# A change to a kernel

A Trainium2 kernel in Tile for eight cores. Each change is traced through the code before it is run; then its result is given, and at the end why.

## The inputs

From the reference program:

~~~python
kernel_name = 'mk_decoder_preln_d1_seqx_r8_2789e7'
~~~

The reference program's inputs, by name, type and shape, before any split over the cores:

~~~text
x: bfloat16 [32, 56, 128]
ctx_1024: bfloat16 [32, 1500, 128]
L0_attn_Wq: bfloat16 [128, 128]
L0_attn_Wk: bfloat16 [128, 128]
L0_attn_Wv: bfloat16 [128, 128]
L0_attn_Wo: bfloat16 [128, 128]
L0_xattn_wq: bfloat16 [128, 128]
L0_xattn_bq: bfloat16 [128]
L0_xattn_wk: bfloat16 [128, 128]
L0_xattn_bk: bfloat16 [128]
L0_xattn_wv: bfloat16 [128, 128]
L0_xattn_bv: bfloat16 [128]
L0_xattn_wo: bfloat16 [128, 128]
L0_xattn_bo: bfloat16 [128]
L0_ffn_w_router: bfloat16 [8, 128]
L0_ffn_w_gate: bfloat16 [256, 128]
L0_ffn_w_down: bfloat16 [8, 128, 256]
~~~

## The kernel

This version passes the check below.

~~~python
import numpy as np
import ml_dtypes
import concourse.bass as bass
from concourse import mybir
F32 = mybir.dt.float32
BF16 = mybir.dt.bfloat16
F16 = mybir.dt.float16
ALU = mybir.AluOpType
AF = mybir.ActivationFunctionType
AX = mybir.AxisListType
ENG = mybir.EngineType
D = 128
H = 16
T = 56
S = 1500
NB = 4
KT = 12
GAMMA = 256.0
EPS = 1e-5
CAP = 280.0
TAIL = 160
SHIFT = 7.0
W4 = 2 * H * T
CH = [(i * 512, min(512, S - i * 512)) for i in range(3)]
def input_shard_spec():
    ax = ("core_a", "core_b", "hbm")
    return {"x": (ax, None, None), "ctx_1024": (ax, None, None)}
def _xpos(length):
    base = (np.arange(0, 8, 2, dtype=np.float32) + np.float32(3.2)) / np.float32(11.2)
    min_pos = -length // 2
    max_pos = length + min_pos
    power = np.arange(min_pos, max_pos, dtype=np.float32) / np.float32(128)
    scale = base[None, :].astype(np.float64) ** power[:, None].astype(np.float64)
    inv_freq = 1.0 / 10000.0 ** (np.arange(4, dtype=np.float64) / 4)
    ang = np.arange(length, dtype=np.float64)[:, None] * inv_freq[None, :]
    return np.sin(ang), np.cos(ang), scale
def _tables():
    p = np.arange(128)
    pair = (p % 8) // 2
    sin, cos, scale = _xpos(S)
    kc = (cos / scale).T[pair] / GAMMA
    ks = (sin / scale).T[pair] / GAMMA
    ktab = np.stack([kc, ks], axis=1).astype(np.float32)
    sin, cos, scale = _xpos(T)
    f = GAMMA * 8.0 ** -0.5
    qc = (cos * scale).T[pair] * f
    qs = (sin * scale).T[pair] * f
    m4 = ((p[:, None] // 8) % 4 == np.arange(4)[None, :]).astype(np.float64)
    qtab = np.stack([np.stack([qc, qs], axis=1), np.stack([qs, -qc], axis=1)], axis=1).astype(np.float32)
    eye = np.eye(128)
    rot = np.zeros((128, 128))
    for i in range(64):
        rot[2 * i, 2 * i + 1] = -1.0
        rot[2 * i + 1, 2 * i] = 1.0
    tri = (p[:, None] <= p[None, :]).astype(np.float64)
    cneg = np.where((p % 64)[:, None] <= np.arange(T)[None, :], 0.0, -30000.0)
    cneg = np.tile(cneg, (1, 4))
    bfc = np.concatenate([eye, rot.T, tri, np.ones((128, 128)), cneg, m4], axis=1).astype(ml_dtypes.bfloat16)
    m32 = np.stack([p % 32 == 0, p % 32 == 1], axis=1).astype(np.float32)
    valid = ((p % 64) < 56).astype(np.float32)[:, None]
    m4s = m4 / np.sqrt(8.0)
    odd = (p // 8) % 2
    hsel = np.stack([odd == 0, odd == 1], axis=1).astype(np.float32)
    sh = np.full((128, 1), -SHIFT)
    t = p % T
    rlim = np.where(t == 0, 1e7, 3.3e5 / (t + 1))[:, None]
    ffc = np.concatenate([eye, m32, valid, m4s, hsel, sh, rlim], axis=1).astype(np.float32)
    rank = np.zeros((8, 8), np.float32)
    for r in range(8):
        rank[r, :r] = 1.0
    return ktab, qtab, bfc, ffc, rank
def kernel(tc, ins, outs):
    nc = tc.nc
    x, ctx, out = ins["x"], ins["ctx_1024"], outs[0]
    ktab_d, qtab_d, bfc_d, ffc_d, rank_d = [
        nc.inline_tensor(a, name="const_%d" % i) for i, a in enumerate(_tables())
    ]
    with (
        tc.sbuf_pool(name="const", bufs=1) as cp,
        tc.sbuf_pool(name="work", bufs=2) as wp,
        tc.psum_pool(name="psum", bufs=1) as pp,
    ):
        def small():
            return pp.tile([128, 512], F32, name="mm", tag="mm", bufs=1)
        def obank():
            return pp.tile([128, 512], F32, name="ob", tag="ob", bufs=1)
        nc.scalar.preload_act_table_set("natural_log_exp_and_others")
        xt = cp.tile([128, 2, D], BF16, name="xt")
        epsc = cp.tile([128, 1], F32, name="epsc")
        xf = x.rearrange("b t d -> (b t) d")
        nc.vector.memset(epsc[:], EPS)
        nc.vector.memset(xt[96:128, 1, :], 0.0)
        wn = cp.tile([128, 8, D], BF16, name="wn")
        names = ["L0_attn_Wq", "L0_attn_Wk", "L0_attn_Wv", "L0_attn_Wo", "L0_xattn_wq", "L0_xattn_wk", "L0_xattn_wv", "L0_xattn_wo"]
        bfc = cp.tile([128, 516 + 4 * T], BF16, name="bfc")
        ffc = cp.tile([128, 139], F32, name="ffc")
        ctxT = cp.tile([128, NB * S], BF16, name="ctxT")
        cflat = ctx.rearrange("b s d -> (b s) d")
        cuts = [0, 1504, 3008, 4512, 6000]
        ktab = cp.tile([128, 2, S], F32, name="ktab")
        qtab = cp.tile([128, 2, 2, T], F32, name="qtab")
        bcol = cp.tile([128, 4], BF16, name="bcol")
        nc.vector.memset(bcol[:, 3:4], 0.0)
        brow = cp.tile([1, D], BF16, name="brow")
        wrn = cp.tile([8, D], BF16, name="wrn")
        wgT = cp.tile([128, 256], BF16, name="wgT")
        wdT = [cp.tile([128, 8 * D], BF16, name="wdT%d" % c) for c in range(2)]
        rankw = cp.tile([128, 8], F32, name="rankw")
        def ctx_load(i):
            nc.sync.dma_start_transpose(out=ctxT[:, cuts[i]:cuts[i + 1]], in_=cflat[cuts[i]:cuts[i + 1], :])
        with tc.manual_schedule(engines={ENG.SP, ENG.Pool}):
            nc.sync.dma_start(out=xt[0:64, 0, :], in_=xf[0:64, :])
            nc.scalar.dma_start(out=xt[64:128, 0, :], in_=xf[56:120, :])
            nc.scalar.dma_start(out=bfc[:, 0:256], in_=bfc_d[:, 0:256])
            nc.sync.dma_start(out=bfc[:, 256:], in_=bfc_d[:, 256:])
            for i in (0, 1, 2, 5):
                nc.gpsimd.dma_start(out=wn[:, i, :], in_=ins[names[i]][:, :])
            nc.gpsimd.dma_start(out=bcol[:, 1:2], in_=ins["L0_xattn_bk"].rearrange("(p o) -> p o", o=1))
            nc.scalar.dma_start(out=ffc[:], in_=ffc_d[:, :])
            nc.scalar.dma_start(out=xt[0:64, 1, :], in_=xf[112:176, :])
            ctx_load(0)
            nc.sync.dma_start(out=xt[64:120, 1, :], in_=xf[168:224, :])
            nc.sync.dma_start(out=ktab[:, :, 1024:S], in_=ktab_d[:, :, 1024:S])
            for i in (6, 3, 7, 4):
                nc.gpsimd.dma_start(out=wn[:, i, :], in_=ins[names[i]][:, :])
            nc.gpsimd.dma_start(out=bcol[:, 0:1], in_=ins["L0_xattn_bq"].rearrange("(p o) -> p o", o=1))
            nc.gpsimd.dma_start(out=bcol[:, 2:3], in_=ins["L0_xattn_bv"].rearrange("(p o) -> p o", o=1))
            nc.gpsimd.dma_start(out=brow[:], in_=ins["L0_xattn_bo"].rearrange("(o p) -> o p", o=1))
            nc.sync.dma_start(out=ktab[:, :, 0:512], in_=ktab_d[:, :, 0:512])
            nc.sync.dma_start(out=qtab[:], in_=qtab_d[:, :, :, :])
            ctx_load(1)
            nc.sync.dma_start(out=ktab[:, :, 512:1024], in_=ktab_d[:, :, 512:1024])
            ctx_load(2)
            ctx_load(3)
            nc.sync.dma_start(out=wrn[:], in_=ins["L0_ffn_w_router"][:, :])
            nc.sync.dma_start_transpose(out=wgT[:], in_=ins["L0_ffn_w_gate"][:, :])
            wdf = ins["L0_ffn_w_down"].rearrange("e d h -> (e d) h")
            for c in range(2):
                nc.sync.dma_start_transpose(out=wdT[c][:], in_=wdf[:, c * 128:(c + 1) * 128])
            pid = nc.sync.partition_id()
            nc.sync.dma_start(out=rankw[:], in_=rank_d[bass.ds(pid, 1), :].broadcast_to((128, 8)))
        e32 = ffc[:, 0:128]
        m32 = ffc[:, 128:130]
        valid = ffc[:, 130:131]
        m4s = ffc[:, 131:135]
        hsel = ffc[:, 135:137]
        shift = ffc[:, 137:138]
        rlim = ffc[0:112, 138:139]
        ebf = bfc[:, 0:128]
        erot = bfc[:, 0:256]
        rotT = bfc[:, 128:256]
        tri = bfc[:, 256:384]
        ones = bfc[:, 384:512]
        cneg = bfc[:, 512:736]
        m4b = bfc[:, 736:740]
        wT = cp.tile([128, 3, D], BF16, name="wT")
        wos = [[cp.tile([128, D], BF16, name="wos%d%d" % (w, h)) for h in range(2)] for w in range(2)]
        xw = cp.tile([128, 2, D], BF16, name="xw")
        wkT = cp.tile([128, D], BF16, name="wkT")
        wvT = cp.tile([128, D], BF16, name="wvT")
        woT = cp.tile([128, D], BF16, name="woT")
        biasq = cp.tile([128, 2], F32, name="biasq")
        biask = cp.tile([128, 2], F32, name="biask")
        bvb = cp.tile([128, D], BF16, name="bvb")
        cbias = cp.tile([128, D], F32, name="cbias")
        kT = [[cp.tile([128, S], F16, name="kT%d_%d" % (b, j)) for j in range(2)] for b in range(NB)]
        vaug = [cp.tile([128, KT, 8, 17], F16, name="vaug%d" % b) for b in range(NB)]
        vself = [cp.tile([128, 8, 17], F16, name="vself%d" % i) for i in range(2)]
        NPT = 5
        HW = W4 // 2
        PT = [[cp.tile([128, HW + 16], BF16, name="pt%d_%d" % (i, h)) for h in range(2)] for i in range(NPT)]
        PS = [[cp.tile([128, HW // 2 + 16], F16, name="ps%d_%d" % (i, h)) for h in range(2)] for i in range(2)]
        mx = [cp.tile([112, 4, 32], BF16, name="mx%d" % i) for i in range(2)]
        M2 = [cp.tile([128, 2, 112], BF16, name="m2_%d" % i) for i in range(2)]
        qbd = [cp.tile([128, 2, 4, T], F16, name="qbd%d" % b) for b in range(NB)]
        AT = [cp.tile([128, 2, 128], F16, name="at%d" % i) for i in range(2)]
        xres = cp.tile([128, 2, D], F32, name="xres")
        rself = cp.tile([112, NB, 8], F32, name="rself")
        rx = cp.tile([112, NB, 8], F32, name="rx")
        for t in vself:
            nc.vector.memset(t[:, :, 16:17], 1.0)
        for t in PS:
            for h in range(2):
                nc.vector.memset(t[h][:, HW // 2:], 0.0)
        for t in PT:
            for h in range(2):
                nc.vector.memset(t[h][:, HW:], 0.0)
        for t in AT:
            nc.vector.memset(t[:], 0.0)
        for t in mx:
            nc.vector.memset(t[:], 0.0)
        for t in vaug:
            nc.vector.memset(t[:, :, :, 16:17], 1.0)
        def ln_stats(src, nm):
            st = wp.tile([128, 6], F32, name="st" + nm)
            mv = wp.tile([128, 2], F32, name="mv" + nm)
            rs = wp.tile([128, 1], F32, name="rs" + nm)
            nc.vector.bn_stats(st[:], src)
            nc.vector.bn_aggr(mv[:], st[:])
            nc.scalar.activation(rs[:], mv[:, 1:2], AF.Ln, bias=epsc[:])
            nc.scalar.activation(rs[:], rs[:], AF.Exp, scale=-0.5)
            return mv, rs
        def ln_apply(src, dst, mr):
            nc.vector.tensor_scalar(dst, src, mr[0][:, 0:1], mr[1][:], ALU.subtract, ALU.mult)
        def layernorm(src, dst, nm):
            ln_apply(src, dst, ln_stats(src, nm))
        def fin_norm(ob, n, rec, nm, A=None):
            op = ob[:, 0:136 * n].rearrange("p (n a c) -> p n a c", n=n, a=8)
            nc.vector.reciprocal(rec, op[0:112, :, :, 16])
            if A is None:
                A = wp.tile([112, n, 128], F16, name="A" + nm)[:]
            nc.vector.tensor_tensor(
                A.rearrange("p n (a c) -> p n a c", a=8),
                op[0:112, :, :, 0:16],
                rec.unsqueeze(3).broadcast_to((112, n, 8, 16)),
                ALU.mult,
            )
            return A
        def self_norm(op2, i):
            op = op2[:, :, 0:136].rearrange("p n (a c) -> p n a c", a=8)
            rec = rself[:, 2 * i:2 * i + 2, :]
            nc.vector.reciprocal(rec, op[0:112, :, :, 16])
            A = wp.tile([112, 2, 128], F16, name="As")
            nc.vector.tensor_tensor(
                A[:].rearrange("p n (a c) -> p n a c", a=8),
                op[0:112, :, :, 0:16],
                rec.unsqueeze(3).broadcast_to((112, 2, 8, 16)),
                ALU.mult,
            )
            return A
        def fin_tr(ob, A, n, at):
            tp = ob[:, 272:272 + 112 * n]
            for i in range(n):
                nc.tensor.matmul(tp[:, 112 * i:112 * (i + 1)], lhsT=A[:, i, :], rhs=ebf[0:112, 0:112], start=True, stop=True)
            nc.vector.tensor_copy(at[:, 0:n, 0:112], tp.rearrange("p (n c) -> p n c", n=n))
        def fin_wo(ob, n, at, w, b0):
            for i in range(n):
                po = 64 * ((b0 + i) % 2)
                for h2 in range(2):
                    nc.tensor.matmul(ob[po:po + 64, 0:128], lhsT=at[:, i, 56 * h2:56 * h2 + 64], rhs=wos[w][h2][:], start=(h2 == 0), stop=(h2 == 1))
        made = set()
        def kproj_chunk(b, c, alloc=None, act=False, pool=True):
            made.add((b, c))
            c0, n = CH[c]
            ps = (alloc or small)()
            nc.tensor.matmul(ps[:, 0:n], lhsT=wkT[:], rhs=ctxT[:, b * S + c0:b * S + c0 + n], start=True, stop=True)
            if not pool:
                for j in range(2):
                    nc.vector.scalar_tensor_tensor(kT[b][j][:, c0:c0 + n], ps[:, 0:n], biask[:, 0:1], ktab[:, j, c0:c0 + n], ALU.add, ALU.mult)
                return
            kt = wp.tile([128, 512], F32, name="kt", bufs=6)
            if act:
                nc.scalar.activation(kt[:, 0:n], ps[:, 0:n], AF.Identity, bias=biask[:, 0:1])
            else:
                nc.vector.tensor_scalar_add(kt[:, 0:n], ps[:, 0:n], biask[:, 0:1])
            for j in range(2):
                nc.gpsimd.tensor_tensor(kT[b][j][:, c0:c0 + n], kt[:, 0:n], ktab[:, j, c0:c0 + n], ALU.mult)
        def key0(kt):
            return kt * 128 if kt < KT - 1 else S - 128
        def vproj_chunk(b, q, alloc, eng=None):
            ps = alloc()
            for j in range(4):
                k0 = b * S + key0(q * 4 + j)
                nc.tensor.matmul(ps[:, j * 128:(j + 1) * 128], lhsT=ctxT[:, k0:k0 + 128], rhs=wvT[:], start=True, stop=True)
            (eng or nc.scalar.copy)(vaug[b][:, q * 4:q * 4 + 4, :, 0:16], ps[:, 0:512].rearrange("p (j a c) -> p j a c", j=4, a=8))
        def m2_build(b, alloc=small):
            made.add((b, "m"))
            tp = alloc()
            nc.tensor.matmul(tp[:, 0:112], lhsT=mx[b % 2][:].rearrange("p a b -> p (a b)"), rhs=ebf[0:112, 0:112], start=True, stop=True)
            nc.vector.tensor_tensor(
                M2[b % 2][:],
                tp[:, 0:112].unsqueeze(1).broadcast_to((128, 2, 112)),
                m32[:].unsqueeze(2).broadcast_to((128, 2, 112)),
                ALU.mult,
            )
        def standin_mm(b, g, ps):
            for j in range(2):
                for r in range(2):
                    nc.tensor.matmul(
                        ps[0:112, j * TAIL:(j + 1) * TAIL],
                        lhsT=qbd[b][32 * g:32 * g + 32, r, 2 * j:2 * j + 2, :].rearrange("p a t -> p (a t)"),
                        rhs=kT[b][r][32 * g:32 * g + 32, S - TAIL:S],
                        start=(r == 0), stop=(r == 1),
                    )
        def standin_piece(b, g):
            ps = small()
            standin_mm(b, g, ps[:])
            nc.vector.tensor_reduce(mx[b % 2][:, g, 0:2], ps[0:112, 0:2 * TAIL].rearrange("p (j s) -> p j s", j=2), AX.X, ALU.max, negate=True)
        xn = cp.tile([128, 2, D], F16, name="xn")
        xnT = [cp.tile([128, 128], F16, name="xnT%d" % i) for i in range(2)]
        skT = [cp.tile([128, 128], F16, name="skT%d" % i) for i in range(2)]
        sq = [cp.tile([128, 2, 4, T], F16, name="sq%d" % i) for i in range(2)]
        xnq = cp.tile([128, 2, D], F16, name="xnq")
        xqT = [cp.tile([128, 128], F16, name="xqT%d" % i) for i in range(2)]
        def self_t(i, ps):
            nc.tensor.matmul(ps[:, 0:128], lhsT=xn[:, i, :], rhs=ebf, start=True, stop=True)
            nc.vector.tensor_copy(xnT[i][:], ps[:, 0:128])
        def self_qkv_mm(i, pq, ps):
            nc.tensor.matmul(pq[:, 0:128], lhsT=wT[:, 0, :], rhs=xnT[i][:], start=True, stop=True)
            nc.tensor.matmul(ps[:, 128:256], lhsT=wT[:, 1, :], rhs=xnT[i][:], start=True, stop=True)
            nc.tensor.matmul(ps[:, 256:384], lhsT=xnT[i][:], rhs=wT[:, 2, :], start=True, stop=True)
            nc.scalar.copy(skT[i][:], ps[:, 128:256])
            nc.scalar.copy(vself[i][:, :, 0:16], ps[:, 256:384].rearrange("p (a c) -> p a c", a=8))
        def self_q(i, pq):
            nc.vector.tensor_tensor(
                sq[i][:],
                pq[:, 0:128].rearrange("p (b t) -> p b t", b=2)[:, :, 0:T].unsqueeze(2).broadcast_to((128, 2, 4, T)),
                m4s.unsqueeze(1).unsqueeze(3).broadcast_to((128, 2, 4, T)),
                ALU.mult,
            )
        def self_mask(pss):
            for g in range(4):
                nc.tensor.matmul(pss[g // 2][:, g % 2, 0:224], lhsT=ebf, rhs=cneg, start=True, stop=False, skip_group_check=True)
        def self_scores(i, pss, bias=shift):
            for bb in range(2):
                for g in range(4):
                    nc.tensor.matmul(
                        pss[g // 2][64 * bb:64 * bb + 64, g % 2, 0:224],
                        lhsT=skT[i][32 * g:32 * g + 32, 64 * bb:64 * bb + 64],
                        rhs=sq[i][32 * g:32 * g + 32, bb, :, :].rearrange("p a b -> p (a b)"),
                        start=False, stop=True, skip_group_check=True,
                    )
            for hf in range(2):
                nc.scalar.activation(
                    PS[i][hf][:, 0:448].rearrange("p (g c) -> p g c", g=2),
                    pss[hf][:, :, 0:224],
                    AF.Exp, bias=bias,
                )
        def self_pv(i, bb, op):
            r = slice(64 * bb, 64 * bb + 64)
            for hp in range(8):
                c0 = (hp % 4) * 112
                nc.tensor.matmul(op[:, hp * 17:hp * 17 + 17], lhsT=PS[i][hp // 4][r, c0:c0 + 128], rhs=vself[i][r, hp, :], start=True, stop=True)
        def self_res(i, ob):
            nc.vector.tensor_tensor(xres[:, i, :], xt[:, i, :], ob[:, 0:128], ALU.add)
        def cross_t(i, ps):
            nc.tensor.matmul(ps[:, 0:128], lhsT=xnq[:, i, :], rhs=ebf, start=True, stop=True)
            nc.vector.tensor_copy(xqT[i][:], ps[:, 0:128])
        def cross_mm(i, ps):
            nc.tensor.matmul(ps[:, 0:128], lhsT=xw[:, 0, :], rhs=xqT[i][:], start=True, stop=True)
            nc.tensor.matmul(ps[:, 128:256], lhsT=xw[:, 1, :], rhs=xqT[i][:], start=True, stop=True)
        def cross_rot(b, ps):
            bb = b % 2
            ts = [wp.tile([128, 2, T], F32, name="qt%d" % j) for j in range(2)]
            for j, t in enumerate(ts):
                src = ps[:, j * 128 + bb * 64:j * 128 + bb * 64 + T].unsqueeze(1).broadcast_to((128, 2, T))
                nc.vector.scalar_tensor_tensor(t[:], src, biasq[:, j:j + 1], qtab[:, j, :, :], ALU.add, ALU.mult)
            qq = wp.tile([128, 2, T], F16, name="qq")
            nc.vector.tensor_tensor(qq[:], ts[0][:], ts[1][:], ALU.add)
            nc.vector.tensor_tensor(
                qbd[b][:],
                qq[:].unsqueeze(2).broadcast_to((128, 2, 4, T)),
                m4b.unsqueeze(1).unsqueeze(3).broadcast_to((128, 2, 4, T)),
                ALU.mult,
            )
        ALLE = {ENG.PE, ENG.Activation, ENG.DVE, ENG.Pool}
        with tc.psum_pool(name="pro", bufs=1) as pro, tc.manual_schedule(engines=ALLE):
            def c2():
                return pro.tile([128, 2, 512], F32, name="c2", tag="c2", bufs=2)
            def fl():
                return pro.tile([128, 512], F32, name="fl", tag="fl", bufs=2)
            def kv(kind, b, q, alloc):
                if kind == "k":
                    kproj_chunk(b, q, alloc, act=True)
                else:
                    vproj_chunk(b, q, alloc)
            sc0 = [c2(), c2()]
            mr0 = ln_stats(xt[:, 0, :], "a")
            ln_apply(xt[:, 0, :], xn[:, 0, :], mr0)
            psw = fl()
            for i in range(3):
                nc.tensor.matmul(psw[:, i * 128:(i + 1) * 128], lhsT=wn[:, i, :], rhs=ebf, start=True, stop=True)
            nc.scalar.copy(wT[:].rearrange("p a b -> p (a b)"), psw[:, 0:384])
            self_mask(sc0)
            self_t(0, fl())
            pq0 = fl()
            self_qkv_mm(0, pq0, fl())
            self_q(0, pq0)
            psk = small()
            nc.tensor.matmul(psk[:, 0:128], lhsT=wn[:, 5, :], rhs=ebf, start=True, stop=True)
            nc.tensor.matmul(psk[:, 128:129], lhsT=ebf, rhs=bcol[:, 1:2], start=True, stop=True)
            nc.scalar.copy(wkT[:], psk[:, 0:128])
            nc.scalar.copy(biask[:, 0:1], psk[:, 128:129])
            self_scores(0, sc0)
            mr1 = ln_stats(xt[:, 1, :], "a")
            kproj_chunk(0, 2, fl, pool=False)
            psv = small()
            for k, i in enumerate((3, 6, 7)):
                nc.tensor.matmul(psv[:, k * 128:(k + 1) * 128], lhsT=wn[:, i, :], rhs=ebf, start=True, stop=True)
            nc.scalar.copy(wvT[:], psv[:, 128:256])
            op0 = c2()
            self_pv(0, 0, op0[:, 0, :])
            self_pv(0, 1, op0[:, 1, :])
            A0 = self_norm(op0, 0)
            kv("k", 0, 0, fl)
            for h2 in range(2):
                nc.scalar.activation(wos[0][h2][:], psv[:, 0:128], AF.Copy, scale=hsel[:, h2:h2 + 1])
            ob = obank()
            fin_tr(ob, A0, 2, AT[0])
            ln_apply(xt[:, 1, :], xn[:, 1, :], mr1)
            kv("v", 0, 0, fl)
            for h2 in range(2):
                nc.scalar.activation(wos[1][h2][:], psv[:, 256:384], AF.Copy, scale=hsel[:, h2:h2 + 1])
            nc.scalar.copy(woT[:], psv[:, 256:384])
            fin_wo(ob, 2, AT[0], 0, 0)
            self_res(0, ob)
            sc1 = [c2(), c2()]
            self_mask(sc1)
            mrb0 = ln_stats(xres[:, 0, :], "b")
            self_t(1, fl())
            psq = obank()
            nc.tensor.matmul(psq[:, 0:256], lhsT=wn[:, 4, :], rhs=erot, start=True, stop=True)
            nc.tensor.matmul(psq[:, 256:257], lhsT=ebf, rhs=bcol[:, 0:1], start=True, stop=True)
            nc.tensor.matmul(psq[:, 257:258], lhsT=rotT, rhs=bcol[:, 0:1], start=True, stop=True)
            ln_apply(xres[:, 0, :], xnq[:, 0, :], mrb0)
            nc.scalar.copy(xw[:].rearrange("p a b -> p (a b)"), psq[:, 0:256])
            nc.scalar.copy(biasq[:], psq[:, 256:258])
            pq1 = fl()
            self_qkv_mm(1, pq1, fl())
            cross_t(0, small())
            self_q(1, pq1)
            psx = obank()
            cross_mm(0, psx)
            kv("k", 1, 2, small)
            self_scores(1, sc1)
            kv("k", 0, 1, fl)
            cross_rot(0, psx)
            kv("v", 0, 1, fl)
            pss = [c2(), c2()]
            for g in range(4):
                standin_mm(0, g, pss[g // 2][:, g % 2, :])
            for hf in range(2):
                nc.vector.tensor_reduce(
                    mx[0][:, 2 * hf:2 * hf + 2, 0:2],
                    pss[hf][0:112, :, 0:2 * TAIL].rearrange("p g (j s) -> p g j s", j=2),
                    AX.X, ALU.max, negate=True,
                )
            banks = [small, fl, fl]
            rest = [("v", 0, 2), ("v", 1, 0), ("k", 1, 0), ("v", 1, 1), ("v", 1, 2), ("k", 1, 1), ("v", 2, 0)]
            for i, r in enumerate(rest):
                if i == 3:
                    m2_build(0, lambda: c2()[:, 0, :])
                    cross_rot(1, psx)
                    nc.vector.tensor_copy(bvb[:], bcol[:, 2:3].broadcast_to((128, 128)))
                kv(*r, banks[i % 3])
            for b in range(2):
                last = nc.gpsimd.memset(vaug[b][0:36, KT - 1, :, :], 0.0)
            tc.hold_ready_signals([list(range(8))], last.ins)
        wrT = cp.tile([128, 8], F32, name="wrT")
        wrc = cp.tile([8, D], F32, name="wrc")
        def moe_weights():
            st = wp.tile([8, 6], F32, name="str")
            mv = wp.tile([8, 2], F32, name="mvr")
            nc.vector.bn_stats(st[:], wrn[:])
            nc.vector.bn_aggr(mv[:], st[:])
            nc.vector.tensor_scalar(wrc[:], wrn[:], mv[:, 0:1], None, ALU.subtract)
        def moe_weights2():
            ps = small()
            nc.tensor.transpose(ps[:, 0:8], wrc[:], e32[0:8, 0:8])
            nc.vector.tensor_copy(wrT[:], ps[:, 0:8])
        mask = cp.tile([128, 2, 8], BF16, name="mask")
        og = cp.tile([128, 2, 8], F32, name="og")
        sume = cp.tile([128, 2], F32, name="sume")
        se = cp.tile([128, 2], F32, name="se")
        U = cp.tile([128, 2, D], F32, name="U")
        nm = cp.tile([128, 2], F32, name="nm")
        eh = cp.tile([128, 256], F32, name="eh")
        hs = cp.tile([128, 256], F32, name="hs")
        ysb = [cp.tile([128, 1024], F16, name="ysb%d" % i) for i in range(2)]
        dg = [cp.tile([128, 8, 128], F16, name="dg%d" % i) for i in range(2)]
        lim = cp.tile([128, 2, 8], F32, name="lim")
        xn2 = cp.tile([128, 2, D], F32, name="xn2")
        x32 = cp.tile([128, 2, 128], F32, name="x32")
        x16 = cp.tile([128, 2, 128], F16, name="x16")
        lg = cp.tile([128, 2, 8], F32, name="lg")
        m8 = cp.tile([128, 2, 8], F32, name="m8")
        hid = cp.tile([128, 2, 256], BF16, name="hid")
        def moe_in(i):
            layernorm(xres[:, i, :], xn2[:, i, :], "c")
        stat0 = []
        def moe_in0a():
            st = wp.tile([128, 6], F32, name="stc")
            mv = wp.tile([128, 2], F32, name="mvc")
            nc.vector.bn_stats(st[:], xres[:, 0, :])
            nc.vector.bn_aggr(mv[:], st[:])
            stat0.append(mv)
        def moe_in0b():
            mv = stat0[0]
            r = wp.tile([128, 1], F32, name="rsc")
            nc.scalar.activation(r[:], mv[:, 1:2], AF.Ln, bias=epsc[:])
            nc.scalar.activation(r[:], r[:], AF.Exp, scale=-0.5)
            ln_apply(xres[:, 0, :], xn2[:, 0, :], (mv, r))
        def moe_t(i):
            ps = small()
            nc.tensor.transpose(ps[:, 0:128], xn2[:, i, :], e32)
            nc.vector.tensor_copy(x32[:, i, :], ps[:, 0:128])
            nc.vector.tensor_copy(x16[:, i, :], ps[:, 0:128])
        def moe_route(i, ps=None):
            if ps is None:
                ps = small()
            nc.tensor.matmul(ps[:, 0:8], lhsT=x32[:, i, :], rhs=wrT[:], start=True, stop=True)
            nc.vector.max(m8[:, i, :], ps[:, 0:8])
            nc.vector.tensor_scalar(mask[:, i, :], ps[:, 0:8], m8[:, i, 1:2], valid, ALU.is_ge, ALU.mult)
            nc.vector.tensor_copy(lg[:, i, :], ps[:, 0:8])
        def hid_mm(i, ps):
            for c in range(2):
                nc.tensor.matmul(ps[:, c * 128:(c + 1) * 128], lhsT=wgT[:, c * 128:(c + 1) * 128], rhs=x16[:, i, :], start=True, stop=True)
        def moe_hid0():
            ps = small()
            hid_mm(0, ps)
            moe_route(0, ps[:, 256:264])
            nc.scalar.activation(eh[:], ps[:, 0:256], AF.Exp, scale=-1.0)
            nc.vector.tensor_copy(hs[:], ps[:, 0:256])
            nc.gpsimd.tensor_scalar(eh[:], eh[:], 1.0, None, ALU.add)
            nc.vector.tensor_scalar(nm[:, 0:1], m8[:, 0, 0:1], -1.0, None, ALU.mult)
        def moe_silu(c):
            sl = slice(128 * c, 128 * c + 128)
            nc.vector.reciprocal(eh[:, sl], eh[:, sl])
            nc.gpsimd.tensor_tensor(hid[:, 0, sl], eh[:, sl], hs[:, sl], ALU.mult)
        def moe_gate0():
            ex = wp.tile([128, 8], F32, name="ex")
            nc.scalar.activation(ex[:], lg[:, 0, :], AF.Exp, bias=nm[:, 0:1], accum_out=sume[:, 0:1])
            nc.gpsimd.tensor_scalar(se[:, 0:1], sume[:, 0:1], 1e-6, None, ALU.mult)
            nc.gpsimd.tensor_tensor(og[:, 0, :], mask[:, 0, :], ex[:], ALU.mult)
        def down_mm(i, n, ps):
            for c in range(2):
                nc.tensor.matmul(ps, lhsT=hid[:, i, c * 128:(c + 1) * 128], rhs=wdT[c][:, n * 512:(n + 1) * 512], start=(c == 0), stop=(c == 1))
        okc = cp.tile([112, 4], BF16, name="okc")
        ex2 = cp.tile([128, 2, 8], F32, name="ex2")
        def check(rec, hi, lo, c):
            r = rec[:].rearrange("p a b -> p (a b)")
            junk = wp.tile([112, 32], F32, name="junk")
            nc.vector.scalar_tensor_tensor(junk[:], r, hi, r, ALU.min, ALU.is_equal, accum_out=okc[:, c:c + 1])
            nc.vector.scalar_tensor_tensor(junk[:], r, lo, r, ALU.max, ALU.is_equal, accum_out=okc[:, c + 1:c + 2])
        with tc.psum_pool(name="main", bufs=1, reuse_waits="tile") as mp:
            pools = [mp, 3]
            def big():
                return pools[0].tile([128, 2, 512], F32, name="sc", tag="sc", bufs=pools[1])
            slots = {}
            def score_mm(n, jj, r, gs):
                b, jp = n // 6, n % 6
                k0 = key0(2 * jp + jj)
                for g in gs:
                    rows = slice(32 * g, 32 * g + 32)
                    nc.tensor.matmul(
                        slots[n][g // 2][:, g % 2, jj * 224:(jj + 1) * 224],
                        lhsT=ones[rows, :] if r == 0 else kT[b][r - 1][rows, k0:k0 + 128],
                        rhs=(M2[b % 2][rows, :, :] if r == 0 else qbd[b][rows, r - 1, :, :]).rearrange("p a t -> p (a t)"),
                        start=(r == 0), stop=(r == 2),
                    )
            def scores_a(n):
                assert (n // 6, "m") in made, n
                slots[n] = []
            def scores_b(n):
                b, jp = n // 6, n % 6
                slots[n] = [big(), big()]
                for jj in range(2):
                    k0 = key0(2 * jp + jj)
                    assert {(b, k0 // 512), (b, (k0 + 127) // 512)} <= made, n
                    for r in range(3):
                        score_mm(n, jj, r, range(4))
                for hf in range(2):
                    nc.scalar.activation(
                        PT[n % NPT][hf][:, 0:HW].rearrange("p (j g c) -> p g j c", j=2, g=2),
                        slots[n][hf][:, :, 0:448].rearrange("p g (j c) -> p g j c", j=2),
                        AF.Exp,
                    )
            def scores(n):
                scores_a(n)
                scores_b(n)
            obs = {}
            def pvmm(n):
                b, jp = n // 6, n % 6
                if jp == 0:
                    obs[b] = obank()
                op = obs[b]
                for jj in range(2):
                    kt = 2 * jp + jj
                    for hp in range(8):
                        c0 = jj * 448 + (hp % 4) * 112
                        nc.tensor.matmul(op[:, hp * 17:hp * 17 + 17], lhsT=PT[n % NPT][hp // 4][:, c0:c0 + 128], rhs=vaug[b][:, kt, hp, :], start=(kt == 0 and hp == 0), stop=(kt == KT - 1), skip_group_check=True)
            def fin_b(b, A):
                fin_tr(obs[b], A, 1, AT[b % 2])
            def fin_c(b):
                fin_wo(obs[b], 1, AT[b % 2], 1, b)
                po = 64 * (b % 2)
                nc.vector.tensor_tensor(xres[po:po + 64, b // 2, :], xres[po:po + 64, b // 2, :], obs[b][po:po + 64, 0:128], ALU.add)
            def late0():
                ob1[0] = obank()
                pad(ob1[0], 6)
                self_pv(1, 0, ob1[0][:])
            def late1():
                ps = small()
                self_pv(1, 1, ps)
                A = wp.tile([112, 2, 128], F16, name="As")
                fin_norm(ob1[0], 1, rself[:, 2:3, :], "s", A[:, 0:1, :])
                fin_norm(ps, 1, rself[:, 3:4, :], "s", A[:, 1:2, :])
                ob1.append(A)
            def late2():
                fin_tr(ob1[0], ob1[1], 2, AT[1])
            def late3():
                fin_wo(ob1[0], 2, AT[1], 0, 0)
                self_res(1, ob1[0])
            stat1 = []
            def late4():
                st = wp.tile([128, 6], F32, name="stb")
                mv = wp.tile([128, 2], F32, name="mvb")
                nc.vector.bn_stats(st[:], xres[:, 1, :])
                nc.vector.bn_aggr(mv[:], st[:])
                stat1.append(mv)
            def late4b():
                r = wp.tile([128, 1], F32, name="rsb")
                nc.scalar.activation(r[:], stat1[0][:, 1:2], AF.Ln, bias=epsc[:])
                nc.scalar.activation(r[:], r[:], AF.Exp, scale=-0.5)
                ln_apply(xres[:, 1, :], xnq[:, 1, :], (stat1[0], r))
            def late5():
                cross_t(1, small())
            def late6(b):
                ps = small()
                cross_mm(1, ps)
                cross_rot(b, ps)
            ob1 = [None]
            K = lambda b, c: [lambda: kproj_chunk(b, c)]
            SI = lambda b, g: [lambda: standin_piece(b, g)]
            F = lambda f, *a: [lambda: f(*a)]
            V = lambda b, q: [lambda: vproj_chunk(b, q, small, nc.vector.tensor_copy)]
            def stand(b):
                return SI(b, 0) + SI(b, 1) + SI(b, 2) + SI(b, 3) + F(m2_build, b)
            def cb():
                ps = small()
                nc.tensor.matmul(ps[:, 0:128], lhsT=bvb[:], rhs=woT[:], start=True, stop=False)
                nc.tensor.matmul(ps[:, 0:128], lhsT=ones[0:1, :], rhs=brow[:], start=False, stop=True)
                nc.vector.tensor_copy(cbias[:], ps[:, 0:128])
                nc.gpsimd.tensor_tensor(xres[:], xres[:], cbias[:].unsqueeze(1).broadcast_to((128, 2, 128)), ALU.add)
            def pad(t, n):
                for _ in range(n):
                    nc.tensor.matmul(t[:, 384:512], lhsT=ebf, rhs=ctxT[:, 0:128], start=False, stop=True, skip_group_check=True)
            plan = {n: ([], []) for n in range(24)}
            plan[1] = (SI(1, 0), [])
            plan[2] = (SI(1, 1), F(late4b))
            plan[3] = (SI(1, 2), SI(1, 3))
            plan[4] = (F(m2_build, 1), F(late5) + F(cb))
            plan[5] = (K(2, 2), [])
            plan[6] = ([], K(2, 0))
            plan[7] = (F(late6, 2), F(late6, 3))
            plan[8] = (SI(2, 0), SI(2, 1))
            plan[9] = (SI(2, 2), SI(2, 3))
            plan[10] = (F(m2_build, 2), K(2, 1) + F(moe_weights))
            plan[11] = (V(2, 1), [])
            plan[12] = ([], K(3, 2) + F(moe_in0a))
            plan[13] = (K(3, 0), F(moe_in0b))
            plan[14] = (SI(3, 0), SI(3, 1))
            plan[15] = (SI(3, 2), SI(3, 3))
            plan[16] = (F(m2_build, 3) + V(2, 2) + F(nc.gpsimd.memset, vaug[2][0:36, KT - 1, :, :], 0.0), [])
            plan[17] = (K(3, 1), F(moe_t, 0))
            plan[18] = ([], V(3, 0) + F(moe_weights2))
            plan[19] = (V(3, 1), [])
            plan[20] = (F(moe_hid0), [])
            plan[21] = (V(3, 2) + F(nc.gpsimd.memset, vaug[3][0:36, KT - 1, :, :], 0.0), F(moe_silu, 0))
            plan[22] = (F(moe_gate0), F(moe_silu, 1))
            plan[4][1].extend(F(check, rself, rlim, 1e-30, 0))
            with tc.manual_schedule(engines=ALLE):
                scores(0)
                scores_a(1)
                A = None
                for n in range(24):
                    b, jp = n // 6, n % 6
                    first, second = plan[n]
                    if n + 1 < 24:
                        scores_b(n + 1)
                    if n == 0:
                        late0()
                        late1()
                    elif n == 1:
                        late2()
                        for f in first:
                            f()
                        late3()
                        late4()
                    elif jp == 0:
                        fin_b(b - 1, A)
                        for f in first:
                            f()
                        fin_c(b - 1)
                    else:
                        for f in first:
                            f()
                        for m in (0, 1, 2) if n == 2 else (n - 1, n) if jp == 1 else (n,):
                            pvmm(m)
                        pad(obs[b], 0 if n in (3, 5, 8, 9, 10, 13, 14, 15, 17, 19, 21) else 2)
                    if n + 2 < 24:
                        scores_a(n + 2)
                    for f in second:
                        f()
                    if jp == 5:
                        A = fin_norm(obs[b], 1, rx[:, b:b + 1, :], "x")
            groups = [list(range(8))]
            every = cp.tile([128, 8, 12], F32, name="every")
            oall = [cp.tile([128, 8, D], BF16, name="oall%d" % i) for i in range(2)]
            ob = [cp.tile([128, D], BF16, name="obt%d" % i) for i in range(2)]
            tot = cp.tile([128, 12], F32, name="tot")
            rl = cp.tile([128, 8], F32, name="rl")
            ew = cp.tile([128, 8, 8], F32, name="ew")
            off = cp.tile([128, 8], F32, name="off")
            room = cp.tile([128, 2, 8], F32, name="room")
            wk = cp.tile([128, 2, 8], F32, name="wk")
            kd = cp.tile([128, 2], F32, name="kd")
            rs = cp.tile([128, 2], F32, name="rs2")
            okb = cp.tile([128, 8, 4], F32, name="okb")
            oks = cp.tile([128, 1], F32, name="oks")
            flag = cp.tile([128, 1], mybir.dt.int32, name="flag")
            with tc.manual_schedule(engines=ALLE):
                dmt, y0, y1 = big(), big(), big()
                down_mm(0, 0, dmt[:, 0, :])
                def warm(k):
                    for _ in range(k):
                        nc.tensor.matmul(y0[:, 0, :], lhsT=ebf, rhs=ctxT[:, 0:512], start=True, stop=True)
                fin_b(3, A)
                down_mm(0, 1, dmt[:, 1, :])
                for n in range(2):
                    nc.scalar.copy(ysb[0][:, n * 512:(n + 1) * 512], dmt[:, n, :])
                fin_c(3)
                xr = xres[:, 1, :]
                t1 = obank()
                pr = t1[:, 128:136]
                ph = small()
                yp = [y0[:, 0, :], y1[:, 0, :]]
                t2, pc_ = y0[:, 1, 0:128], y1[:, 1, :]
                warm(2)
                nc.tensor.transpose(t1[:, 0:128], xr, e32)
                mr = ln_stats(xr, "c")
                nc.scalar.preload_act_table_set("exp_and_others")
                nc.vector.tensor_copy(x32[:, 1, :], t1[:, 0:128])
                check(rx, 1e30, 1e-30, 2)
                warm(2)
                nc.tensor.matmul(pr, lhsT=x32[:, 1, :], rhs=wrT[:], start=True, stop=True)
                ln_apply(xr, xn2[:, 1, :], mr)
                nc.vector.max(m8[:, 1, :], pr)
                warm(2)
                nc.tensor.transpose(t2, xn2[:, 1, :], e32)
                nc.vector.tensor_scalar(mask[:, 1, :], pr, m8[:, 1, 1:2], valid, ALU.is_ge, ALU.mult)
                nc.vector.tensor_copy(x16[:, 1, :], t2)
                nc.tensor.matmul(pc_[:, 16:24], lhsT=ones, rhs=mask[:, 0, :], start=True, stop=False)
                nc.tensor.matmul(pc_[:, 16:24], lhsT=ones, rhs=mask[:, 1, :], start=False, stop=True)
                nc.tensor.matmul(pc_[:, 24:28], lhsT=ones[0:112, :], rhs=okc[:], start=True, stop=True)
                nc.vector.tensor_copy(tot[:], pc_[:, 16:28])
                warm(0)
                hid_mm(1, ph)
                pc2 = pc_[:, 32:48]
                nc.tensor.matmul(pc2[:, 0:8], lhsT=tri, rhs=mask[:, 0, :], start=True, stop=True)
                nc.tensor.matmul(pc2[:, 8:16], lhsT=ones, rhs=mask[:, 0, :], start=True, stop=False)
                nc.tensor.matmul(pc2[:, 8:16], lhsT=tri, rhs=mask[:, 1, :], start=False, stop=True)
                th = wp.tile([128, 256], F32, name="th")
                nc.scalar.activation(th[:], ph[:, 0:256], AF.Tanh, scale=0.5)
                nc.vector.tensor_copy(rl[:], pr)
                nc.vector.tensor_scalar(nm[:, 1:2], m8[:, 1, 0:1], mr[1][:], -1.0, ALU.mult, ALU.mult)
                nc.vector.tensor_scalar(lim[:].rearrange("p a b -> p (a b)"), pc2, -1.0, CAP, ALU.mult, ALU.add)
                nc.vector.scalar_tensor_tensor(hid[:, 1, :], th[:], 1.0, ph[:, 0:256], ALU.add, ALU.mult)
                nc.scalar.activation(ex2[:, 1, :], rl[:], AF.Exp, scale=mr[1][:], bias=nm[:, 1:2], accum_out=sume[:, 1:2])
                nc.gpsimd.tensor_scalar(se[:, 1:2], sume[:, 1:2], 1e-6, None, ALU.mult)
                nc.gpsimd.tensor_tensor(og[:, 1, :], mask[:, 1, :], ex2[:, 1, :], ALU.mult)
                warm(3)
                for n in range(2):
                    down_mm(1, n, yp[n])
                for n in range(4):
                    nc.scalar.activation(ysb[1][:, n * 256:(n + 1) * 256], yp[n // 2][:, (n % 2) * 256:(n % 2 + 1) * 256], AF.Copy, scale=0.5)
            with tc.collective(replica_groups=groups, shared_outs=[every[:]], sems=1) as cc:
                inc = cc.remote_dma_broadcast_einops(every[:], tot[:], remote_sem=cc.sems[0], repeat="R p f -> S p R f")
                cc.wait_inc(cc.sems[0], inc, acquire=[every[:]])
            with tc.manual_schedule(engines=ALLE):
                nc.vector.tensor_tensor(ew[:], every[:, :, 0:8], rankw[:].unsqueeze(2).broadcast_to((128, 8, 8)), ALU.mult)
                nc.vector.tensor_reduce(off[:], ew[:].rearrange("p r e -> p e r"), AX.X, ALU.add)
                nc.vector.tensor_tensor(room[:], lim[:], off[:].unsqueeze(1).broadcast_to((128, 2, 8)), ALU.subtract)
                for i in range(2):
                    nc.vector.scalar_tensor_tensor(wk[:, i, :], room[:, i, :], 0.0, og[:, i, :], ALU.is_ge, ALU.mult, accum_out=kd[:, i:i + 1])
                nc.gpsimd.tensor_tensor(dg[0][:, 4:8, :], ebf.unsqueeze(1).broadcast_to((128, 4, 128)), wk[:, 0, 4:8].unsqueeze(2).broadcast_to((128, 4, 128)), ALU.mult)
                for e in range(4):
                    nc.vector.tensor_scalar(dg[1][:, e, :], ebf, wk[:, 1, e:e + 1], None, ALU.mult)
                for e in range(3):
                    nc.scalar.activation(dg[0][:, e, :], ebf, AF.Copy, scale=wk[:, 0, e:e + 1])
                nc.vector.tensor_scalar(dg[0][:, 3, :], ebf, wk[:, 0, 3:4], None, ALU.mult)
                nc.vector.tensor_tensor(rs[:], kd[:], se[:], ALU.add)
                nc.vector.reciprocal(rs[:], rs[:])
                for e in range(4, 8):
                    nc.vector.tensor_scalar(dg[1][:, e, :], ebf, wk[:, 1, e:e + 1], None, ALU.mult)
                po = [dmt[:, 1, 0:128], t1[:, 256:384]]
                for i, e0 in ((1, 0), (0, 0), (0, 4), (1, 4)):
                    for e in range(e0, e0 + 4):
                        nc.tensor.matmul(po[i], lhsT=dg[i][:, e, :], rhs=ysb[i][:, e * 128:(e + 1) * 128], start=(e == 0), stop=(e == 7))
                for i in range(2):
                    nc.vector.scalar_tensor_tensor(ob[i][:], po[i], rs[:, i:i + 1], xres[:, i, :], ALU.mult, ALU.add)
                nc.scalar.activation(okb[:], every[:, :, 8:12], AF.Copy, accum_out=oks[:])
                nc.gpsimd.tensor_scalar(flag[:], oks[:], 8 * 4 * 112 * 32 - 0.5, None, ALU.is_lt)
            with tc.collective(replica_groups=groups, shared_outs=[oall[0][:], oall[1][:]], sems=2) as cc:
                for i in range(2):
                    inc = cc.remote_dma_broadcast_einops(oall[i][:], ob[i][:], remote_sem=cc.sems[i], repeat="R p f -> S p R f")
                for i in range(2):
                    cc.wait_inc(cc.sems[i], inc, acquire=[oall[i][:]])
            dst = out.rearrange("(r i b) t d -> i b t r d", r=8, i=2, b=2)
            for i in range(2):
                for b2, eng in ((0, nc.sync), (1, nc.scalar)):
                    eng.dma_start(out=dst[i, b2], in_=oall[i][64 * b2:64 * b2 + T, :, :])
        bad = nc.values_load(flag[0:1, 0:1], min_val=0, max_val=1)
        with tc.If(bad != 0), tc.psum_pool(name="slow", bufs=1) as sp:
            pools[:] = [sp, 3]
            for i in range(2):
                for bb in range(2):
                    for g in range(4):
                        ps = small()
                        for j in range(2):
                            o = ps[0:112, j * T:(j + 1) * T]
                            nc.tensor.matmul(o, lhsT=cneg[0:T, 0:112], rhs=ebf[0:T, 0:T], start=True, stop=False)
                            nc.tensor.matmul(
                                o,
                                lhsT=sq[i][32 * g:32 * g + 32, bb, 2 * j:2 * j + 2, :].rearrange("p a t -> p (a t)"),
                                rhs=skT[i][32 * g:32 * g + 32, 64 * bb:64 * bb + T],
                                start=False, stop=True,
                            )
                        nc.vector.tensor_reduce(mx[bb][:, g, 0:2], ps[0:112, 0:2 * T].rearrange("p (j s) -> p j s", j=2), AX.X, ALU.max, negate=True)
                    m2_build(bb)
                pss = [big(), big()]
                self_mask(pss)
                for bb in range(2):
                    m2 = M2[bb][:].rearrange("p a t -> p (a t)")
                    for g in range(4):
                        rows = slice(32 * g, 32 * g + 32)
                        nc.tensor.matmul(pss[g // 2][64 * bb:64 * bb + 64, g % 2, 0:224], lhsT=ones[rows, 0:64], rhs=m2[rows, :], start=False, stop=True, skip_group_check=True)
                self_scores(i, pss, 0.0)
                op0 = big()
                for bb in range(2):
                    self_pv(i, bb, op0[:, bb, :])
                As = self_norm(op0, i)
                o1 = obank()
                fin_tr(o1, As, 2, AT[i])
                fin_wo(o1, 2, AT[i], 0, 0)
                self_res(i, o1)
                layernorm(xres[:, i, :], xnq[:, i, :], "b")
                nc.vector.tensor_tensor(xres[:, i, :], xres[:, i, :], cbias[:], ALU.add)
                cross_t(i, small())
                ps = small()
                cross_mm(i, ps)
                for bb in range(2):
                    cross_rot(2 * i + bb, ps)
            cm = cp.tile([112, 8, 3], F32, name="cm")
            for b in range(NB):
                for gj in range(8):
                    g, j = gj // 2, gj % 2
                    for c, (c0, n) in enumerate(CH):
                        ps = small()
                        for r in range(2):
                            nc.tensor.matmul(
                                ps[0:112, 0:n],
                                lhsT=qbd[b][32 * g:32 * g + 32, r, 2 * j:2 * j + 2, :].rearrange("p a t -> p (a t)"),
                                rhs=kT[b][r][32 * g:32 * g + 32, c0:c0 + n],
                                start=(r == 0), stop=(r == 1),
                            )
                        nc.vector.tensor_reduce(cm[:, gj, c:c + 1], ps[0:112, 0:n], AX.X, ALU.max)
                nc.vector.tensor_reduce(mx[b % 2][:, :, 0:2], cm[:].rearrange("p (g j) c -> p g j c", j=2), AX.X, ALU.max, negate=True)
                m2_build(b)
                for n in range(6 * b, 6 * b + 6):
                    scores(n)
                    pvmm(n)
                A = fin_norm(obs[b], 1, rx[:, b:b + 1, :], "x")
                fin_b(b, A)
                fin_c(b)
            yt = []
            for i in range(2):
                moe_in(i)
                moe_t(i)
                moe_route(i)
                nc.vector.tensor_scalar(nm[:, i:i + 1], m8[:, i, 0:1], -1.0, None, ALU.mult)
                nc.scalar.activation(ex2[:, i, :], lg[:, i, :], AF.Exp, bias=nm[:, i:i + 1], accum_out=sume[:, i:i + 1])
                nc.vector.tensor_scalar(se[:, i:i + 1], sume[:, i:i + 1], 1e-6, None, ALU.mult)
                nc.vector.tensor_tensor(og[:, i, :], mask[:, i, :], ex2[:, i, :], ALU.mult)
                ps = small()
                hid_mm(i, ps)
                nc.scalar.activation(eh[:], ps[:, 0:256], AF.Exp, scale=-1.0)
                nc.vector.tensor_scalar(eh[:], eh[:], 1.0, None, ALU.add)
                nc.vector.reciprocal(eh[:], eh[:])
                nc.vector.tensor_tensor(hid[:, i, :], eh[:], ps[:, 0:256], ALU.mult)
                y = big()
                for n in range(2):
                    down_mm(i, n, y[:, n, :])
                yt.append(y)
            o1 = obank()
            nc.tensor.matmul(o1[:, 16:24], lhsT=ones, rhs=mask[:, 0, :], start=True, stop=False)
            nc.tensor.matmul(o1[:, 16:24], lhsT=ones, rhs=mask[:, 1, :], start=False, stop=True)
            nc.vector.tensor_copy(tot[:, 0:8], o1[:, 16:24])
            o2 = small()
            nc.tensor.matmul(o2[:, 0:8], lhsT=tri, rhs=mask[:, 0, :], start=True, stop=True)
            nc.tensor.matmul(o2[:, 8:16], lhsT=ones, rhs=mask[:, 0, :], start=True, stop=False)
            nc.tensor.matmul(o2[:, 8:16], lhsT=tri, rhs=mask[:, 1, :], start=False, stop=True)
            nc.vector.tensor_scalar(lim[:].rearrange("p a b -> p (a b)"), o2[:, 0:16], -1.0, CAP, ALU.mult, ALU.add)
            with tc.collective(replica_groups=groups, shared_outs=[every[:]], sems=1) as cc:
                inc = cc.remote_dma_broadcast_einops(every[:], tot[:], remote_sem=cc.sems[0], repeat="R p f -> S p R f")
                cc.wait_inc(cc.sems[0], inc, acquire=[every[:]])
            nc.vector.tensor_tensor(ew[:], every[:, :, 0:8], rankw[:].unsqueeze(2).broadcast_to((128, 8, 8)), ALU.mult)
            nc.vector.tensor_reduce(off[:], ew[:].rearrange("p r e -> p e r"), AX.X, ALU.add)
            nc.vector.tensor_tensor(room[:], lim[:], off[:].unsqueeze(1).broadcast_to((128, 2, 8)), ALU.subtract)
            for i in range(2):
                nc.vector.scalar_tensor_tensor(wk[:, i, :], room[:, i, :], 0.0, og[:, i, :], ALU.is_ge, ALU.mult, accum_out=kd[:, i:i + 1])
            nc.vector.tensor_tensor(rs[:], kd[:, 0:2], se[:], ALU.add)
            nc.vector.reciprocal(rs[:], rs[:])
            for i in range(2):
                for e in range(8):
                    y = yt[i][:, e // 4, (e % 4) * 128:(e % 4 + 1) * 128]
                    if e == 0:
                        nc.vector.tensor_scalar(U[:, i, :], y, wk[:, i, 0:1], None, ALU.mult)
                    else:
                        nc.vector.scalar_tensor_tensor(U[:, i, :], y, wk[:, i, e:e + 1], U[:, i, :], ALU.mult, ALU.add)
                nc.vector.scalar_tensor_tensor(ob[i][:], U[:, i, :], rs[:, i:i + 1], xres[:, i, :], ALU.mult, ALU.add)
            with tc.collective(replica_groups=groups, shared_outs=[oall[0][:], oall[1][:]], sems=2) as cc:
                for i in range(2):
                    inc = cc.remote_dma_broadcast_einops(oall[i][:], ob[i][:], remote_sem=cc.sems[i], repeat="R p f -> S p R f")
                for i in range(2):
                    cc.wait_inc(cc.sems[i], inc, acquire=[oall[i][:]])
            for i in range(2):
                for b2, eng in ((0, nc.sync), (1, nc.scalar)):
                    eng.dma_start(out=dst[i, b2], in_=oall[i][64 * b2:64 * b2 + T, :, :])
~~~

## The check

Each version is built for the chip and then run in the instruction-level simulator with its race detector on. The run must end, and the outputs must be finite and agree with the reference within bounds. A version can fail by a data race, a semaphore race, a deadlock, NaN or inf, wrong values, a read of memory that it has not written, or a refusal by the build. The simulator fills memory that was never written with NaN and refuses most reads of bytes that still belong to an earlier tile. Tile gives a tile its slot at its first write; tiles of one tag take their slots in the order in which the code first writes them, while other ready work may be reordered; a deadlock over slots is found when the kernel is built.

## Change 1, to the kernel above

~~~diff
--- before.py
+++ after.py
@@ -443,6 +443,8 @@
                     cross_rot(1, psx)
                     nc.vector.tensor_copy(bvb[:], bcol[:, 2:3].broadcast_to((128, 128)))
                 kv(*r, banks[i % 3])
+                for _ in range(1):
+                    nc.tensor.matmul(psx[:, 384:512], lhsT=ebf, rhs=ctxT[:, 0:128], start=True, stop=True)
             for b in range(2):
                 last = nc.gpsimd.memset(vaug[b][0:36, KT - 1, :, :], 0.0)
             tc.hold_ready_signals([list(range(8))], last.ins)
@@ -635,6 +637,7 @@
             def pad(t, n):
                 for _ in range(n):
                     nc.tensor.matmul(t[:, 384:512], lhsT=ebf, rhs=ctxT[:, 0:128], start=False, stop=True, skip_group_check=True)
+            PADS = (3, 6, 6, 4, 6, 3, 3, 3, 1, 1, 3, 3, 3, 3, 1, 1, 3, 3, 3, 3, 3, 3, 3, 3)
             plan = {n: ([], []) for n in range(24)}
             plan[1] = (SI(1, 0), [])
             plan[2] = (SI(1, 1), F(late4b))
@@ -687,7 +690,7 @@
                             f()
                         for m in (0, 1, 2) if n == 2 else (n - 1, n) if jp == 1 else (n,):
                             pvmm(m)
-                        pad(obs[b], 0 if n in (3, 5, 8, 9, 10, 13, 14, 15, 17, 19, 21) else 2)
+                        pad(obs[b], PADS[n])
                     if n + 2 < 24:
                         scores_a(n + 2)
                     for f in second:
~~~

### Trace

1. The diff, in order.
 - Hunk 1 adds one PE matmul per trip of the `rest` loop (7 trips). It writes `psx[:, 384:512]` (tag "ob", bufs=1) with `start=True`, from `ebf` and `ctxT[:, 0:128]`.
 - Hunk 2 adds the tuple `PADS`, 24 entries.
 - Hunk 3 replaces the pad count 0/2 by `PADS[n]`, on `obs[b][:, 384:512]`.

2. Operands of hunk 1. `lhsT` is bf16 [128,128], `rhs` is bf16 [128,128], and the output is 128 fp32 columns inside one 2 KiB bank. `ctx_load(0)` writes `ctxT[:, 0:1504]` and the `bfc[:, 0:256]` load writes `ebf`. `kproj_chunk(0, 0)` already reads those ctx columns. The operands are legal and written.

3. Does the new write disturb values that `cross_rot` still needs? `cross_mm(0, psx)` writes columns 0:256 and both groups stop there. `start=True` clears bits of the bank, not data. At i = 0, 1, 2 the matmul touches 384:512, and `cross_rot(1, psx)` at i = 3 still finds columns 64..119 and 192..247 intact.

4. Is there a bank conflict between PE and DVE? `cross_rot(0, psx)` is traced before trip 0, and `cross_rot(1, psx)` follows the write of trip 2 and precedes that of trip 3. All name one tile, so Tile puts same-bank accesses of two engines in order. No unordered pair remains.

5. Can PE's new wait close a cycle? At trip 3, PE issues the `m2_build` matmul, then the kv matmuls, then the new matmul, which waits for DVE's `cross_rot(1)`. DVE needs only the earlier `m2_build` matmul before that. The kv evacuation is on ScalarE and precedes nothing that this matmul feeds. Trip 6 is the last, and DVE owes nothing to it. No cycle forms.

6. The slot. `psx` now lives to trip 6. The next "ob" tile is `ob1[0] = obank()` in `late0`, whose first write is a PE matmul, later on the same queue. The handover order is available.

7. Hunk 3, range and trips. `len(PADS)` is 24, and n runs 0..23. Only the `else` branch uses it: n = 2 gives 6, n = 3 gives 4, n = 4 gives 6, n = 5 gives 3, n = 14 gives 1, n = 23 gives 3.
 `pvmm` at kt = 0, hp = 0 uses `start=True` on 128 output partitions, so all bits of the bank clear before any pad of that `obs[b]`. The first pad overwrites and later ones add `ctxT` values. Columns 0:136 are not touched, and `fin_norm` reads only those. `fin_tr` and `fin_wo` start their own groups. At n = 5, 3 pads now precede `fin_norm`, on the same tile, hence ordered.

8. What do the written-bits look like when `ob1[0]` is first written? `late0` does `pad(ob1[0], 6)` before `self_pv(1, 0, ob1[0][:])`, and the pad is `start=False`, with no start before it in that tile. So the result depends on bits the previous tile left.
 - Before the change, the last TensorE write in the bank was `cross_mm`'s second matmul, `start=True`, columns 128:256. It cleared the whole bank's bits and set only 128:256. Columns 384:512 were clear, so the first pad overwrote them.
 - After the change, the last write is trip 6's matmul, `start=True`, on 384:512. Those are the columns whose bits are now set.

9. What does the first pad do then? The Trainium skill's PSUM page says a matmul without `first_mm` accumulates where the bit is set. So pad 1 adds to the bytes written as `psx`, inside a tile that has never written 384:512. That is a read of an earlier tile's bytes. `skip_group_check=True` silences only the group check.

10. Would the numbers suffer otherwise? `self_pv` starts its groups in 0:136, and `fin_tr` overwrites 272:384 and 384:496 with `start=True` before reading. The stale sum is finite and unread, so wrong values are not expected. The fault rests on whether the accumulation counts as a read of old bytes; the printed lines do not show how the check treats it.

11. Weighing. Hunks 2 and 3 are harmless, and races and cycles close by steps 4 to 6. The one substantive change is the bit state of columns 384:512 at `late0`: an overwrite becomes an accumulation onto `psx`'s leftover data, on every schedule, since both are in order on PE. The forecast is a refused read of another tile's data at the first pad of `late0`; a pass remains if the accumulation is not checked as a read.

Verdict before the run: it reads memory that it has not written, or goes out of bounds (chance of passing: 42 in 100).

### Result

The version read memory that it had not written, or went out of bounds.

~~~text
concourse.bass_interp.WorkerFailure: Worker process crashed during simulation: 1 (exit code 1), 2 (exit code 1), 3 (exit code 1), 4 (exit code 1), 5 (exit code 1), 6 (exit code 1), 7 (exit code 1), 8 (exit code 1)
Worker 1 raised RuntimeError: Attempt to read data for psum tensor ob_602 (id: 39) accessed memory that's potentially conflicting with
- ob_394 (line 86, id: 21)
(The other workers' errors are in this exception's `raised`, and on stderr.)
~~~

## Trying a fix

Steps 8 and 9 found this fault. `ob_602` is likely `ob1[0]` and `ob_394` likely `psx`, both of tag "ob". The added matmul must leave the written-bits of columns 384:512 clear; targeting free columns 256:384 does so and keeps every warm-up matmul.

~~~diff
--- before.py
+++ after.py
@@ -445,5 +445,5 @@
                 kv(*r, banks[i % 3])
                 for _ in range(1):
-                    nc.tensor.matmul(psx[:, 384:512], lhsT=ebf, rhs=ctxT[:, 0:128], start=True, stop=True)
+                    nc.tensor.matmul(psx[:, 256:384], lhsT=ebf, rhs=ctxT[:, 0:128], start=True, stop=True)
             for b in range(2):
                 last = nc.gpsimd.memset(vaug[b][0:36, KT - 1, :, :], 0.0)
~~~

The last `psx` matmul clears the bank's bits and sets only columns 256:384, so the first pad in `late0` overwrites 384:512. `cross_rot` reads below column 248, and `self_pv` and `fin_tr` start their own groups, so the set bits harm nothing. Counts, space and queue order stay as they were. A second fault behind the first read is possible, but the raised `PADS` counts all follow a starting `pvmm`. Chance of passing: 93 in 100.

The patched version passed the check.

The run confirms that with the added matmul on columns 256:384 the refused read is gone and no other fault shows; the patched version was not run on a chip. The patch cures the fault: the first pad overwrites again. It gives up no matmul, pad or overlap. By the code, moving `pad(ob1[0], 6)` behind `self_pv` in `late0` would mend it too, since `self_pv` starts its groups and so clears the bank's bits; that was not run. The new pad counts passed only together with hunk 1.

## Why change 1 failed

The rule is on the Trainium skill's PSUM page: a matmul without `first_mm` adds where the written-bit is set and overwrites where it is clear, and `first_mm` clears the bits of the whole 2 KiB bank on the 32-partition quadrants that the matmul writes, not the data. Before the change `cross_mm`'s second matmul, on 128:256, was the last write to the bank, so 384:512 was clear for the first pad.

By the code, a chip would not give wrong results from the failing version: the sum is finite, `fin_tr` rewrites 384:496 with `start=True`, and 496:512 of that tile is not read.

The trace in hindsight. The forecast of a refused read was right. Steps 8 and 9 decided it and hold. Step 10 left open whether an accumulation counts as a read of old bytes; the message settles that it does. The patched version still has a first pad that depends on inherited bits, now clear in 384:512.

One step overstates. Step 5 says "DVE needs only the earlier `m2_build` matmul before that", but `cross_rot(1, psx)` also reads what `cross_mm(0, psx)` wrote and, being on one bank with them, follows the new matmuls of trips 0 to 2, as step 4 itself says. All are earlier on PE, so the conclusion that no cycle forms stands.

To carry over. When a change adds a PSUM matmul to a tile whose slot passes to another, check which columns' written-bits are set after its last matmul, and whether the next tile writes any of those columns with `start=False` before a `start=True` matmul has cleared their bits.
